# A change to a kernel

A Trainium2 kernel in raw Bass. Each change is traced through the code before it is run; then its result is given, and at the end why.

## The inputs

From the reference program:

~~~python
kernel_name = 'mk_adaln_attn_ffn_d1_seqx_r8_6647e6'
~~~

The reference program's inputs, by name, type and shape:

~~~text
x: float32 [4, 256, 128]
fside_Bx1x1024x16_0: float32 [4, 1, 128, 16]
cond_1024: float32 [4, 128]
L0_cond_W: float32 [128, 128]
L0_cond_fc_bias: float32 [128]
L0_attn_Wq: float32 [128, 1024]
L0_attn_Wkv: float32 [128, 2048]
L0_attn_Wo: float32 [1024, 128]
L0_attn_bo: float32 [128]
L0_attn_rel_emb: float32 [129, 64]
L0_cond2_W_z: float32 [128, 128]
L0_cond2_U_z: float32 [128, 128]
L0_cond2_C_z: float32 [128, 128]
L0_cond2_b_z: float32 [128]
L0_cond2_W_r: float32 [128, 128]
L0_cond2_U_r: float32 [128, 128]
L0_cond2_C_r: float32 [128, 128]
L0_cond2_b_r: float32 [128]
L0_cond2_W: float32 [128, 128]
L0_cond2_U: float32 [128, 128]
L0_cond2_C: float32 [128, 128]
L0_cond2_b: float32 [128]
L0_ffn_gate_w: float32 [8, 128]
L0_ffn_w_gate: float32 [8, 64, 128]
L0_ffn_w_up: float32 [8, 64, 128]
L0_ffn_w_down: float32 [8, 128, 64]
~~~

## The kernel

This version passes the check below. Parts that the changes do not touch are left out, as marked.

~~~python
from contextlib import ExitStack
import concourse.bass as bass
from concourse import mybir
F32 = mybir.dt.float32
F16 = mybir.dt.float16
BF16 = mybir.dt.bfloat16
U32 = mybir.dt.uint32
ALU = mybir.AluOpType
ACT = mybir.ActivationFunctionType
B, T, D = 4, 256, 128
RANK = 16
HEADS, DH = 16, 64
PAIRS = HEADS // 2
INNER = HEADS * DH
POS = 64
RELS = 2 * POS + 1
SCALE = DH ** -0.5
EXPERTS, HID = 8, 64
LOWEST = 3.0e38
SPLIT = 4096.0
CT = 32
CHUNKS = T // CT
ROWS = CT * B
UNITS = CHUNKS * 4 * B
QUADS = UNITS // 4
EW = T + CT - 1
PITCH = EW + 1
E_RING, SKEW_RING, POS_RING, Q_RING, Z_RING = 3, 4, 12, 8, 3
LEAD = 22
PREP_LEAD = 32
PROJ_LAG = 17
WIDE = 60
FILLER = 512
TILES = B * T // 128
JOBS = (("q", 0, 0), ("q", 1, 1), ("rel", 0, 2), ("k", 0, 3), ("k", 1, 0), ("A", 0, 1), ("A", 1, 2), ("R", 0, 7), ("R", 1, 6),
        ("A", 2, 3), ("A", 3, 0), ("R", 2, 5), ("R", 3, 2), ("R", 4, 7), ("R", 5, 6),
        ("v", 0, 3), ("v", 1, 0), ("y", 0, 5), ("y", 1, 2), ("B", 0, 7), ("B", 1, 6), ("B", 2, 3), ("B", 3, 0))
TILE_AT = (209, 217, 225, 230, 235, 242, 247, T)
FFN_PE = {0: (0, 1), 1: (2, 3), 2: (4, 5), 3: (6, 7), 4: (8,), 10: (19,), 11: (21,), 12: (23, 24), 13: (25, 27), 14: (28,)}
FFN_DVE = {1: (2,), 2: (4, 6), 3: (8,), 4: (11,), 10: (17,)}
FFN_ACT = {2: (6,), 4: (10,), 5: (14,), 11: (22,), 12: (26,), 15: (30,)}
LAST_DVE = {1: (2,), 2: (4, 6), 3: (8,), 4: (10, 12), 10: (18, 20)}
FFN_LEN = 16
GM_WHOLE, AH_WHOLE = range(TILES - 1), range(TILES - 2)
F_BANKS = ((4, 7), (2, 3), (5, 0))
W_AT = 194
SEED_AT = 22
AHEAD = 6
PAST = 2 * (UNITS - LEAD)
def build(nc, x, side, cond, w_cond, fc_bias, wq, wkv, wo, bo, rel,
          w_z, u_z, c_z, b_z, w_r, u_r, c_r, b_r, w_c, u_c, c_c, b_c,
          gate_w, w_gate, w_up, w_down, out):
    with ExitStack() as ctx:
        def sb(name, shape, dt=F32):
            return ctx.enter_context(nc.sbuf_tensor(name, shape, dt))
        def sem(name):
            return ctx.enter_context(nc.semaphore(name))
        bank = [ctx.enter_context(nc.psum_tensor(f"bank{i}", [128, 512], F32)) for i in range(8)]
        skew = nc.dram_tensor("skew", (SKEW_RING, 128, 4, PITCH), F32, kind="Internal").ap()
        ident = sb("ident", [128, 128])
        flip = sb("flip", [128, 128])
        iota = sb("iota", [128, EXPERTS])
        zeros = sb("zeros", [128, 512], F16)
        x_nat = sb("x_nat", [128, B * T // 128, D])
# ... lines 65 to 74 left out
        wc = sb("wc", [128, 3, D])
        gate_nat = sb("gate_nat", [EXPERTS, D])
        ffn_nat = sb("ffn_nat", [128, 3, 512])
        xT = sb("xT", [128, B * T])
# ... lines 79 to 111 left out
        trz = sb("trz", [128, 2, 2, B])
        st = {n: sb(n, [128, 2, WIDE if dt == F16 else B], dt) for n, dt in (
            ("hh", F32), ("q8", F32), ("b1", F16), ("b8", F32), ("b2", F16), ("z8", F32), ("g8", F32))}
        h0 = sb("h0", [128, 1, B])
        hist = sb("hist", [128, T, B])
        ffnT = sb("ffnT", [128, 3, 512])
        gateT = sb("gateT", [128, EXPERTS])
        lg = sb("lg", [128, 3, EXPERTS])
        top = sb("top", [128, 3, 8])
        idx = sb("idx", [128, 3, 8], U32)
        idxf = sb("idxf", [128, 3])
        rw = sb("rw", [128, 3])
        rw2 = sb("rw2", [128, 3])
        act_pad = sb("act_pad", [128, 1])
        pad = sb("pad", [128, 4])
        mask = sb("mask", [128, 3, EXPERTS])
        gm = sb("gm", [128, EXPERTS, HID])
        sg = sb("sg", [128, 2, EXPERTS, HID])
        aT = sb("aT", [128, 4, 128])
        y_out = sb("y_out", [128, D])
        ld = {n: sem(f"ld_{n}") for n in ("x", "cond", "rel", "wq", "wkv", "wo", "gru", "ffn")}
        consts, zeros_ok = sem("consts"), sem("zeros_ok")
        setup_pe, setup_act, setup_dve = sem("setup_pe"), sem("setup_act"), sem("setup_dve")
        job_pe, job_act, job_dve = sem("job_pe"), sem("job_act"), sem("job_dve")
        yc_ok, far_done, far_ok = sem("yc_ok"), sem("far_done"), sem("far_ok")
        vb_done, vb_ok, u_self, u_ok = sem("vb_done"), sem("vb_ok"), sem("u_self"), sem("u_ok")
# ... lines 138 to 152 left out
        lg_ok, top_ok, idx_ok, idxf_ok, rwt_ok, mask_ok = (sem(n) for n in ("lg_ok", "top_ok", "idx_ok", "idxf_ok", "rwt_ok", "mask_ok"))
        gm_ok, sg_ok, ah_ok, aT_ok, y_ok = (sem(n) for n in ("gm_ok", "sg_ok", "ah_ok", "aT_ok", "y_ok"))
        stored = sem("stored")
        block = ctx.enter_context(nc.Block())
# ... lines 157 to 163 left out
        def job_heads(kind, a):
            if kind == "R":
                return [a % 2 + 2 * h for h in range(3 * (a // 2), min(PAIRS, 3 * (a // 2) + 3))]
            return [a % 2 + 2 * h for h in range(4 * (a // 2), 4 * (a // 2) + 4)]
        def job_move(copy, kind, a, src):
# ... lines 169 to 174 left out
            heads = job_heads(kind, a)
            n = RELS if kind == "R" else D
            return copy({"A": qk, "R": qr, "B": vo}[kind][:, heads[0]:heads[-1] + 1:2, :],
                        src[:, 0:n * len(heads)].rearrange("p (h d) -> p h d", d=n))
        def x_bank(duo):
            return bank[1] if duo < PREP_LEAD // 2 and duo % 2 else bank[4]
        def window(q):
            c0 = q // 4 * CT
            return max(0, c0 - CT), max(0, CT - c0), min(2 * POS, EW + CT - c0)
        def e_move(copy, duo):
            q, h = duo // 2, 2 * (duo % 2)
            at, k0, k1 = window(q)
            return copy(e_sb[:, q % E_RING, h:h + 2, at:at + k1 - k0],
                        x_bank(duo)[:, 0:256].rearrange("p (h k) -> p h k", h=2)[:, :, k0:k1])
        def fill_left(copy, q, h0_, h1):
            left = window(q)[0]
            return copy(e_sb[:, q % E_RING, h0_:h1, 0:left],
                        far[:, q // 4, 4 * (q % 4) + h0_:4 * (q % 4) + h1].unsqueeze(2).broadcast_to([128, h1 - h0_, left]))
        def fill_right(copy, q):
            right = EW - window(q)[0] - window(q)[2] + window(q)[1]
            return copy(e_sb[:, q % E_RING, :, EW - right:EW],
                        e_sb[:, q % E_RING, :, EW - right - 1:EW - right].broadcast_to([128, 4, right]))
        def q_move(copy, duo):
            q, h = duo // 2, 2 * (duo % 2)
            return copy(qp3[:, q % Q_RING, :, h:h + 2], x_bank(duo)[:, 256:512].rearrange("p (h n) -> p n h", h=2))
        def tiles_at(t, of):
            for tau in range(TILES):
                for k in of.get(t - TILE_AT[tau], ()):
                    yield tau, k
        def upto(tau, half, whole):
            before = sum(1 if i in whole else 2 for i in range(tau))
            return before + (1 if tau in whole else half + 1)
        def f_bank(tau, j):
            return bank[F_BANKS[tau % 3][j]]
        def seed(copy, c, gate):
            return copy(pre(gate, c, 0, 128).rearrange("p (t b) -> p t b", b=B), vbias[:, gate:gate + 1, :].broadcast_to([128, CT, B]))
        def by_act(duo):
            return duo // 2 + 1 if duo < PREP_LEAD // 2 else duo + 1 - PREP_LEAD // 4
        def by_dve(duo):
            return min((duo + 1) // 2, PREP_LEAD // 4)
        def s_bank(n):
            return bank[7] if n < LEAD and n % 2 else bank[2]
        def t_bank(n):
            return bank[0] if n < LEAD - 1 and n % 2 else bank[3]
        def z_part(n):
            return bank[6][:, 256:384] if n < LEAD - 2 else bank[3][:, 256:384]
        def pre(gate, c, k, n=B):
            if gate == 1:
                return bank[1][:, c % 2 * 128 + k * B:c % 2 * 128 + k * B + n]
            return bank[6 if c % 2 else 0][:, gate * 128 + k * B:gate * 128 + k * B + n]
        @block.sync
        def _(sp):
            sp.dma_start(x_nat[:, :, :], x.rearrange("b (a p) d -> p (b a) d", p=128)).then_inc(ld["x"], 16)
            sp.dma_start(f_nat[:, :, :], side.rearrange("b a p r -> p (b a) r")).then_inc(ld["cond"], 16)
            for e in range(2):
                sp.dma_start(rel_nat[:, e, :], rel[0:128, :]).then_inc(ld["rel"], 16)
                sp.dma_start(relT[e * DH:(e + 1) * DH, 2 * POS:RELS], rel[2 * POS:RELS, :].rearrange("a d -> d a")).then_inc(ld["rel"], 16)
            sp.wait_ge(ld["wkv"], 16)
            sp.dma_start(wo_sb[:, :, :], wo.rearrange("(u p) d -> p u d", p=128)).then_inc(ld["wo"], 16)
            sp.dma_start(cols[:, 1:2], col(bo)).then_inc(ld["gru"], 16)
            for k, (w_, u_, c_, b_) in enumerate(((w_r, u_r, c_r, b_r), (w_z, u_z, c_z, b_z), (w_c, u_c, c_c, b_c))):
                sp.dma_start(cols[:, k + 2:k + 3], col(b_)).then_inc(ld["gru"], 16)
                sp.dma_start(wc[:, k, :], c_).then_inc(ld["gru"], 16)
                sp.dma_start(wx[:, k, :], w_).then_inc(ld["gru"], 16)
                sp.dma_start(wu[:, k, :], u_).then_inc(ld["gru"], 16)
            def load_ffn():
                sp.dma_start(gate_nat[:, :], gate_w).then_inc(ld["ffn"], 16)
                for j, w_ in enumerate((w_gate, w_up)):
                    sp.dma_start(ffn_nat[:, j, :].rearrange("p (a d) -> p a d", a=4),
                                 w_.rearrange("e n d -> (e n) d").rearrange("(a p) d -> p a d", p=128)).then_inc(ld["ffn"], 16)
                sp.dma_start(ffn_nat[:, 2, :].rearrange("p (e n) -> p e n", e=EXPERTS),
                             w_down.rearrange("e d n -> d e n")).then_inc(ld["ffn"], 16)
            def skew_quad(q):
                sp.wait_ge(e_act, by_act(2 * q + 1))
                sp.wait_ge(e_dve, by_dve(2 * q + 1))
                sp.wait_ge(fill_ok, min(q + 1, PREP_LEAD // 4))
                if q >= PREP_LEAD // 4:
                    sp.wait_ge(fill_act, 2 * (q - PREP_LEAD // 4) + 2)
                for n in range(4 * (q - SKEW_RING), 4 * (q - SKEW_RING) + 4):
                    if n >= 0:
                        sp.wait_ge(pos_in[n % POS_RING], 16 * (n // POS_RING + 1))
                sp.dma_start(skew[q % SKEW_RING, :, :, 0:EW], e_sb[:, q % E_RING, :, 0:EW]).then_inc(e_stored[q % SKEW_RING], 16)
            def unskew_unit(n):
                q, b = n // 4, n % 4
                if b == 0:
                    sp.wait_ge(e_stored[q % SKEW_RING], 16 * (q // SKEW_RING + 1))
                if n >= POS_RING:
                    sp.wait_ge(s_ready, n - POS_RING + 1)
                src = skew[q % SKEW_RING]
                src = bass.AP(tensor=src.tensor, offset=src.offset + b * CT * 4 * PITCH + CT - 1,
                              ap=[[4 * PITCH - 1, CT], [PITCH, 4], [1, T]])
                sp.dma_start(pos[:, n % POS_RING, :], src).then_inc(pos_in[n % POS_RING], 16)
            def store(tau):
                sp.wait_ge(y_ok, tau + 1)
                sp.dma_start(out[:, tau * CT:(tau + 1) * CT, :].rearrange("b t d -> t b d"), y_out[:, :]).then_inc(stored, 16)
            for q in range(QUADS):
                if q < 2 or q > AHEAD:
                    skew_quad(q)
                if 1 <= q < AHEAD:
                    skew_quad(q + 1)
                for b in range(4):
                    unskew_unit(4 * q + b)
                if q == AHEAD:
                    load_ffn()
            for tau in range(TILES):
                store(tau)
            sp.wait_ge(stored, 16 * TILES)
        @block.gpsimd
        def _(pool):
            pool.memset(ident[:, :], 0.0).then_inc(consts, 1)
            pool.memset(flip[:, :], 0.0).then_inc(consts, 1)
            pool.wait_ge(consts, 2)
            pool.affine_select(out=ident[:, :], in_=ident[:, :], compare_op=ALU.not_equal, fill=1.0,
                               base=0, pattern=[[-1, 128]], channel_multiplier=1).then_inc(consts, 1)
            pool.affine_select(out=flip[:, :], in_=flip[:, :], compare_op=ALU.not_equal, fill=1.0,
                               base=-127, pattern=[[1, 128]], channel_multiplier=1).then_inc(consts, 1)
            for e in range(EXPERTS):
                pool.memset(iota[:, e:e + 1], float(e))
            pool.wait_ge(setup_act, 6)
            for c in range(CHUNKS):
                pool.tensor_copy(yc[:, c, :, :], yT[:, :].rearrange("p (b t) -> p b t", b=B)[:, :, c * CT:(c + 1) * CT]).then_inc(yc_ok, 1)
            def fill(q):
                if q >= E_RING:
                    pool.wait_ge(e_stored[(q - E_RING) % SKEW_RING], 16 * ((q - E_RING) // SKEW_RING + 1))
                pool.wait_ge(e_act, by_act(2 * q + 1))
                pool.wait_ge(e_dve, by_dve(2 * q + 1))
                fill_right(pool.tensor_copy, q).then_inc(fill_ok, 1)
            for q in range(4):
                fill(q)
            pool.wait_ge(ld["gru"], 208)
            pool.tensor_copy(parts[:, 0, :], wu[:, 0, :]).then_inc(u_self, 1)
            pool.wait_ge(u_self, 1)
            pool.tensor_tensor(up32[:, :], wu[:, 0, :], parts[:, 0, :], ALU.subtract).then_inc(u_self, 1)
            pool.wait_ge(u_self, 2)
            pool.tensor_copy(parts[:, 1, :], up32[:, :]).then_inc(u_self, 1)
            pool.wait_ge(u_self, 3)
            pool.tensor_tensor(parts[:, 2, :], up32[:, :], parts[:, 1, :], ALU.subtract).then_inc(u_self, 1)
            for j in range(2):
                pool.tensor_scalar(u32[:, j, :], wu[:, j, :], 0.5 / SPLIT, None, ALU.mult).then_inc(u_ok, 1)
            pool.tensor_scalar(uc[:, :], wu[:, 2, :], 0.25 / SPLIT, None, ALU.mult).then_inc(u_ok, 1)
            pool.wait_ge(u_self, 4)
            pool.tensor_scalar(uw[:, :, :], parts[:, :, :], -0.25 / SPLIT, None, ALU.mult).then_inc(u_ok, 1)
            for q in range(4, PREP_LEAD // 4):
                fill(q)
        @block.tensor
        def _(pe):
            def mm(o, w_, x_, start=True, stop=True):
                return pe.matmul(o, w_, x_, start=start, stop=stop, skip_group_check=True)
            def free(j):
                at_bank = JOBS[j][2]
                for last in range(j):
                    if JOBS[last][2] == at_bank and last % 2 == 0:
                        pe.wait_ge(job_act, last // 2 + 1)
                    elif JOBS[last][2] == at_bank:
                        pe.wait_ge(job_dve, last // 2 + 1)
            def job(j):
# ... lines 331 to 333 left out
                if kind in ("q", "k", "v"):
                    w_ = wq_sb if kind == "q" else wkv_sb
                    at = (4 * a + (PAIRS if kind == "v" else 0)) * 128
                    for i in range(4):
                        ins = pe.transpose(o[:, i * 128:(i + 1) * 128], w_[:, at + i * 128:at + (i + 1) * 128], ident[:, :])
                elif kind == "rel":
                    ins = pe.transpose(o[:, 0:128], rel_nat[:, :, :].rearrange("p a d -> p (a d)"), flip[:, :])
# ... lines 341 to 394 left out
            def prep(m):
                c, h, duo, e = m // HEADS, m % HEADS, m // 2, m % 2
                if e == 0:
                    before = duo - 2 if duo <= PREP_LEAD // 2 else duo - 1
                    if before >= 0 and (before % 2 == 0 or before >= PREP_LEAD // 2):
                        pe.wait_ge(e_act, by_act(before))
                        pe.wait_ge(q_act, by_act(before))
                    elif before >= 0:
                        pe.wait_ge(e_dve, by_dve(before))
                        pe.wait_ge(q_dve, by_dve(before))
                    if h == 0:
                        pe.wait_ge(yc_ok, c + 1)
                o = x_bank(duo)
                _, k0, k1 = window(m // 4)
                if e == 0:
                    mm(o[:, 0:256].rearrange("p (h k) -> p h k", h=2)[:, :, k0:k1], yc2[:, c, :], qr[:, h:h + 2, k0:k1])
                else:
                    for j in range(2):
                        ins = mm(o[:, 256 + j * 128:256 + (j + 1) * 128], qk[:, h - 1 + j, :], yc2[:, c, :])
                    ins.then_inc(pr_done, 1)
            def scores(n):
                q, b = n // 4, n % 4
                pe.wait_ge(q_act, by_act(2 * q + 1))
                pe.wait_ge(q_dve, by_dve(2 * q + 1))
                if n >= 2:
                    pe.wait_ge(s_ready, n - 1 if n <= LEAD else n)
                mm(s_bank(n)[:, 0:T], qp2[:, q % Q_RING, b, :], yT[:, b * T:(b + 1) * T]).then_inc(s_done, 1)
            def transposes(n):
                pe.wait_ge(pn_ok, n + 1)
                if n < LEAD - 1 and n >= 2:
                    pe.wait_ge(pt_ok, n - 1)
                if n >= LEAD - 1:
# ... lines 427 to 438 left out
            def project(m):
                q, h = m // 4, m % HEADS
                if m % 4 == 0:
                    pe.wait_ge(z_ok, m + 4)
                if h == 0 and m:
                    pe.wait_ge(x1_ready, m // HEADS)
                mm(bank[5][:, 0:128], vo[:, h, :], z2[:, q % Z_RING, m % 4, :], start=(h == 0), stop=(h == HEADS - 1)).then_inc(pj_done, 1)
# ... lines 446 to 503 left out
                if n >= 1:
                    transposes(n - 1)
                if n == 6:
                    pe.wait_ge(vb_ok, 1)
                if n >= 6:
                    project(n - 6)
            def spare(t):
                if t <= W_AT + 16:
                    return bank[6]
                if t < TILE_AT[1]:
                    pe.wait_ge(s_ready, UNITS)
                    return bank[2]
                for tau in range(TILES - 1):
                    u = t - TILE_AT[tau]
                    if u >= 13 and (tau + 3 >= TILES or t < TILE_AT[tau + 3]):
                        pe.wait_ge(aT_ok, 2 * tau + 2)
                        return f_bank(tau, 0)
                    if 5 <= u < 10:
                        pe.wait_ge(gm_ok, upto(tau, 1, GM_WHOLE))
                        return f_bank(tau, 0)
                return None
            def filler(t, n=FILLER):
                free = spare(t)
                if free is not None:
                    mm(free[:, 0:n], uw[:, 0, :], zeros[:, 0:n])
            def gate_input(c, gate):
                mm(pre(gate, c, 0, 128), wx[:, gate, :], x1f[:, c * 128:(c + 1) * 128], start=False)
            pe.wait_ge(e_act, PREP_LEAD // 4)
# ... lines 532 to 539 left out
            def weights(t):
                first = {W_AT: 0, W_AT + 2: 2, W_AT + 6: 4}.get(t)
                if first is not None:
                    j = first // 2
                    if j == 0:
                        pe.wait_ge(ld["ffn"], 64)
                        pe.wait_ge(e_act, by_act(UNITS // 2 - 1))
                        pe.wait_ge(q_act, by_act(UNITS // 2 - 1))
                    if j == 2:
                        pe.wait_ge(w_ok, 2)
                    for k in range(4):
                        ins = pe.transpose(bank[(4, 7)[j % 2]][:, k * 128:(k + 1) * 128], ffn_nat[:, j, k * 128:(k + 1) * 128], ident[:, :])
                    ins.then_inc(w_done, 1)
                if t == W_AT + 8:
                    pe.wait_ge(w_ok, 4)
                    pe.transpose(bank[7][:, 0:EXPERTS], gate_nat[:, :], ident[0:EXPERTS, 0:EXPERTS]).then_inc(w_done, 1)
                return 2 if first is not None else 0
            def tile_stage(tau, k):
                rows = slice(tau * 128, (tau + 1) * 128)
                f1, f2 = f_bank(tau, 0), f_bank(tau, 1)
                if k == 0:
                    pe.wait_ge(w_ok, 7)
                    pe.wait_ge(d8_ok, (tau + 1) * CT + 1)
                    if tau == 1:
                        pe.wait_ge(z_ok, UNITS)
                        pe.wait_ge(s_ready, UNITS)
                    if tau == 2:
                        pe.wait_ge(x1_ready, CHUNKS)
                        pe.wait_ge(hh_ok, T - CT)
                    if tau >= 3:
                        pe.wait_ge(y_ok, tau - 2)
                    mm(f2[:, 0:EXPERTS], hf[:, rows], gateT[:, :]).then_inc(lg_done, 1)
                if 1 <= k < 5:
                    q = k - 1
                    if q == 0 and tau >= 3:
                        pe.wait_ge(aT_ok, 2 * tau - 4)
                    ins = mm(f1[:, q * 128:(q + 1) * 128], hf[:, rows], ffnT[:, 0, q * 128:(q + 1) * 128])
                    if q == 3:
                        ins.then_inc(g_done, 1)
                if 5 <= k < 9:
                    q = k - 5
                    if q == 0:
                        pe.wait_ge(lg_ok, tau + 1)
                    ins = mm(f2[:, q * 128:(q + 1) * 128], hf[:, rows], ffnT[:, 1, q * 128:(q + 1) * 128])
                    if q == 3:
                        ins.then_inc(u_done, 1)
                if k in (19, 21):
                    half = (k - 19) // 2
                    pe.wait_ge(ah_ok, upto(tau, half, AH_WHOLE))
                    for q in range(2 * half, 2 * half + 2):
                        ins = pe.transpose(f1[:, q * 128:(q + 1) * 128], sg[:, tau % 2, 2 * q:2 * q + 2, :].rearrange("p e n -> p (e n)"), ident[:, :])
                    ins.then_inc(at_done, 1)
                if k == 23:
                    pe.wait_ge(ah_ok, upto(tau, 1, AH_WHOLE))
                    mm(f2[:, 0:D], x1f[:, rows], ident[:, :], stop=False)
                if k in (24, 25, 27, 28):
                    q = (24, 25, 27, 28).index(k)
                    pe.wait_ge(aT_ok, 2 * tau + 1 + q // 2)
                    ins = mm(f2[:, 0:D], aT[:, q, :], ffnT[:, 2, q * 128:(q + 1) * 128], start=False, stop=(q == 3))
                    if q == 3:
                        ins.then_inc(y_done, 1)
            def between(t):
                s, there = (t - 1) // 2, 0
                if t % 2 == 1 and LEAD + s < UNITS:
                    scores(LEAD + s)
                    there += 2
                elif t and t % 2 == 0 and PREP_LEAD + s < UNITS:
                    prep(PREP_LEAD + s)
                    there += 2
                there += weights(t)
                for tau, k in list(tiles_at(t - 1, FFN_PE))[1:]:
                    tile_stage(tau, k)
                    there += k > 0
                if t:
                    for _ in range(2 - there):
                        filler(t)
            def beside(t):
                s, there = t // 2, 0
                if t % 2 == 0 and LEAD + s - 2 < UNITS:
                    values(LEAD + s - 2)
                    there += 2
# ... lines 621 to 623 left out
                        there += 1
                    if s == 0:
                        project(PROJ_LAG - 1)
                    if PROJ_LAG + s < UNITS:
                        project(PROJ_LAG + s)
                        there += 1
                if t == 6:
                    pe.wait_ge(z_ok, LEAD - 2)
                    mm(bank[6][:, :], uw[:, 0, :], zeros[:, :]).then_inc(bits6_set, 1)
                for tau, k in list(tiles_at(t, FFN_PE))[:1]:
                    tile_stage(tau, k)
                    there += k > 0
                if t >= PAST:
                    for _ in range(1 - there):
                        filler(t)
                    filler(t, FILLER // 2)
            for t in range(T):
                c, k = divmod(t, CT)
                now, before = t % 2, 1 - t % 2
                d8 = hist[:, t - 1:t, :] if t else h0[:, :, :]
                between(t)
                if t:
                    pe.wait_ge(hh_ok, t)
                if k == CT - 1 and c + 1 < CHUNKS:
                    pe.wait_ge(x1_ready, c + 2)
                    gate_input(c + 1, 0)
                pe.wait_ge(b1_ok, t + 1)
                for j in range(3):
                    mm(pre(0, c, k, WIDE), uw[:, j, :], st["b1"][:, before, :], start=False)
                pe.wait_ge(b2_ok, t + 1)
                for j in range(2):
                    mm(pre(0, c, k, WIDE), uw[:, j, :], st["b2"][:, before, :], start=False)
                pe.wait_ge(g8_ok, t + 1)
                mm(pre(0, c, k), u32[:, 0, :], st["g8"][:, before, :], start=False).then_inc(r_pre, 1)
                if k == CT - 1 and c + 1 < CHUNKS:
                    gate_input(c + 1, 1)
                if t == 0:
                    gate_input(c, 1)
                if k == SEED_AT + 5 and c + 1 < CHUNKS:
                    pe.wait_ge(seed_ok, c + 2)
                pe.wait_ge(d8_ok, t + 1)
                mm(pre(1, c, k), u32[:, 1, :], d8, start=False).then_inc(z_pre, 1)
                beside(t)
                if k == CT - 1 and c + 1 < CHUNKS:
                    gate_input(c + 1, 2)
                pe.wait_ge(q8_ok, t + 1)
                mm(pre(2, c, k), uc[:, :], st["q8"][:, now, :], start=False).then_inc(c_pre, 1)
            for tau, k in list(tiles_at(T - 1, FFN_PE))[1:]:
                tile_stage(tau, k)
            for t in range(T, T + FFN_LEN):
                for tau, k in tiles_at(t, FFN_PE):
                    tile_stage(tau, k)
        @block.scalar
        def _(act):
            act.dma_start(w_nat[:, :], w_cond).then_inc(ld["cond"], 16)
            act.dma_start(cond_nat[:, :], cond).then_inc(ld["cond"], 16)
            act.dma_start(cols[:, 0:1], col(fc_bias)).then_inc(ld["cond"], 16)
            act.dma_start(wq_sb[:, :], wq).then_inc(ld["wq"], 16)
            act.dma_start(wkv_sb[:, :], wkv).then_inc(ld["wkv"], 16)
            cp = lambda o, i: act.activation(o, i, ACT.Copy)
            def job(j):
                kind, a, at_bank = JOBS[j]
                act.wait_ge(job_pe, j + 1)
                job_move(cp, kind, a, bank[at_bank]).then_inc(job_act, 1)
# ... lines 688 to 700 left out
            def move_e(duo):
                q = duo // 2
                act.wait_ge(pr_done, duo + 1)
                if q >= E_RING:
                    act.wait_ge(e_stored[(q - E_RING) % SKEW_RING], 16 * ((q - E_RING) // SKEW_RING + 1))
                e_move(cp, duo).then_inc(e_act, 1)
            def move_q(duo):
                q = duo // 2
                act.wait_ge(pr_done, duo + 1)
                if q >= Q_RING:
                    act.wait_ge(s_done, 4 * (q - Q_RING) + 4)
                q_move(cp, duo).then_inc(q_act, 1)
            def fill(q, second):
                if not second:
                    act.wait_ge(e_stored[(q - E_RING) % SKEW_RING], 16 * ((q - E_RING) // SKEW_RING + 1))
                act.wait_ge(far_ok, 1)
                if window(q)[2] + window(q)[0] - window(q)[1] >= EW:
                    ins = fill_left(cp, q, 2 if second else 0, 4 if second else 2)
                elif second:
                    act.wait_ge(e_act, by_act(2 * q + 1))
                    ins = fill_right(cp, q)
                else:
                    ins = fill_left(cp, q, 0, 4)
                ins.then_inc(fill_act, 1)
            def exps(n):
                act.wait_ge(s_ready, n + 1)
                if n >= 2:
                    act.wait_ge(t_done, n - 1)
                act.activation(p_sb[:, n % 2, :], s_sb[:, n % 2, :], ACT.Exp, bias=nmax[:, n % 8:n % 8 + 1], scale=-1.0,
                               accum_out=rsum[:, n % 8:n % 8 + 1]).then_inc(p_ready, 1)
            def move_pt(n):
                act.wait_ge(t_done, n + 1)
                act.wait_ge(v_done, n - 1)
                cp(pt_sb[:, n % 2, :], t_bank(n)[:, 0:T]).then_inc(pt_ok, 1)
            def move_z(n):
                q, b = n // 4, n % 4
                act.wait_ge(v_done, n + 1)
                if b == 0 and q >= Z_RING:
                    act.wait_ge(pj_done, 4 * (q - Z_RING) + 4)
                cp(z_sb[:, q % Z_RING, :, b, :], z_part(n).rearrange("p (t h) -> p h t", h=4)).then_inc(z_ok, 1)
            def move_eq(duo):
                move_e(duo)
                move_q(duo)
# ... lines 744 to 756 left out
            for n in range(LEAD):
                exps(n)
                if n < PREP_LEAD - HEADS and n % 4 == 1:
                    move_e((HEADS + n) // 2)
                    move_q((HEADS + n) // 2)
# ... lines 762 to 768 left out
            def weights(t):
                if (t - W_AT) % 2 == 0 and 0 <= t - W_AT < 12:
                    i = (t - W_AT) // 2
                    j, half = i // 2, i % 2
                    part = slice(half * 256, half * 256 + 256)
                    act.wait_ge(w_done, j + 1)
                    act.activation(ffnT[:, j, part], bank[(4, 7)[j % 2]][:, part], ACT.Copy, scale=1.0 if j == 2 else 0.5 / SPLIT).then_inc(w_ok, 1)
                if t == W_AT + 12:
                    act.wait_ge(w_done, 4)
                    act.activation(gateT[:, :], bank[7][:, 0:EXPERTS], ACT.Copy, scale=0.5 / SPLIT).then_inc(w_ok, 1)
            def tile_stage(tau, k):
                if k == 6:
                    act.wait_ge(top_ok, tau + 1)
                    act.activation(rw[:, tau % 3:tau % 3 + 1], top[:, tau % 3, 0:1], ACT.Tanh, scale=0.5).then_inc(rwt_ok, 1)
                if k in (10, 14):
                    half = (k - 10) // 4
                    act.wait_ge(gm_ok, upto(tau, half, GM_WHOLE))
                    if tau >= 2:
                        act.wait_ge(at_done, 2 * tau - 2)
                    act.activation(sg[:, tau % 2, 4 * half:4 * half + 4, :], gm[:, 4 * half:4 * half + 4, :], ACT.Silu).then_inc(sg_ok, 1)
                if k in (22, 26):
                    half = (k - 22) // 4
                    act.wait_ge(at_done, 2 * tau + half + 1)
                    act.wait_ge(y_done, tau)
                    if half == 0:
                        act.wait_ge(at_done, 2 * tau + 2)
                    cp(aT[:, 2 * half:2 * half + 2, :].rearrange("p a n -> p (a n)"),
                       f_bank(tau, 0)[:, half * 256:(half + 1) * 256]).then_inc(aT_ok, 1)
                if k == 30:
                    act.wait_ge(y_done, tau + 1)
                    if tau:
                        act.wait_ge(stored, 16 * tau)
                    cp(y_out[:, :], f_bank(tau, 1)[:, 0:D]).then_inc(y_ok, 1)
            for t in range(T):
                (s, odd), (c, k) = divmod(t, 2), divmod(t, CT)
                if t and not odd and LEAD + s - 1 < UNITS:
                    exps(LEAD + s - 1)
                if odd:
                    if LEAD + s - 2 < UNITS:
                        move_z(LEAD + s - 2)
                    if s and s % 2 == 0 and PREP_LEAD + s - 1 < UNITS:
                        move_q((PREP_LEAD + s - 1) // 2)
                    if s % 4 == 3 and PREP_LEAD + s < UNITS:
                        fill((PREP_LEAD + s) // 4, False)
                    if s % 4 == 1 and PREP_LEAD // 4 < (PREP_LEAD + s) // 4 <= QUADS:
                        fill((PREP_LEAD + s) // 4 - 1, True)
                now = t % 2
                act.wait_ge(r_pre, t + 1)
                act.activation(trz[:, now, 0, :], pre(0, c, k), ACT.Tanh, scale=0.5).then_inc(tr_ok, 1)
                act.wait_ge(z_pre, t + 1)
                act.activation(trz[:, now, 1, :], pre(1, c, k), ACT.Tanh, scale=0.5).then_inc(tz_ok, 1)
                if odd and LEAD + s - 1 < UNITS:
                    move_pt(LEAD + s - 1)
                if not odd and s and s % 2 == 0 and PREP_LEAD + s - 1 < UNITS:
                    move_e((PREP_LEAD + s - 1) // 2)
                if c + 1 < CHUNKS and k in (SEED_AT, SEED_AT + 4):
                    if t == SEED_AT:
                        act.wait_ge(bits6_set, 1)
                    ins = seed(cp, c + 1, 0 if k == SEED_AT else 1)
                    if k == SEED_AT + 4:
                        ins.then_inc(seed_ok, 1)
                if c + 1 < CHUNKS and k == SEED_AT - 4:
                    if t == SEED_AT - 4:
                        act.wait_ge(bits6_set, 1)
                    seed(cp, c + 1, 2)
                weights(t)
                for tau, k_ in tiles_at(t, FFN_ACT):
                    tile_stage(tau, k_)
                act.wait_ge(c_pre, t + 1)
                act.activation(st["hh"][:, now, :], pre(2, c, k), ACT.Tanh).then_inc(hh_ok, 1)
            for t in range(T, T + FFN_LEN):
                for tau, k in tiles_at(t, FFN_ACT):
                    tile_stage(tau, k)
        @block.vector
        def _(dve):
            cp = dve.tensor_copy
            stt = dve.scalar_tensor_tensor
            def job(j):
                kind, a, at_bank = JOBS[j]
                dve.wait_ge(job_pe, j + 1)
                job_move(cp, kind, a, bank[at_bank]).then_inc(job_dve, 1)
# ... lines 850 to 882 left out
            def normalize(n):
                dve.wait_ge(p_ready, n + 1)
                dve.reciprocal(rinv[:, n % 8:n % 8 + 1], rsum[:, n % 8:n % 8 + 1]).then_inc(rinv_ok, 1)
                dve.wait_ge(rinv_ok, n + 1)
                dve.tensor_scalar(p_sb[:, n % 2, :], p_sb[:, n % 2, :], rinv[:, n % 8:n % 8 + 1], None, ALU.mult).then_inc(pn_ok, 1)
            def move_pt(n):
                dve.wait_ge(t_done, n + 1)
                if n >= 2:
                    dve.wait_ge(v_done, n - 1)
                cp(pt_sb[:, n % 2, :], t_bank(n)[:, 0:T]).then_inc(pt_ok, 1)
            def residual(c):
                dve.wait_ge(pj_done, (c + 1) * HEADS)
                dve.wait_ge(ld["gru"], 208)
                stt(x1T[:, c * CT:(c + 1) * CT, :].rearrange("p t b -> p b t"), bank[5][:, 0:128].rearrange("p (b t) -> p b t", b=B),
                    cols[:, 1:2], xT[:, :].rearrange("p (b t) -> p b t", b=B)[:, :, c * CT:(c + 1) * CT],
                    ALU.add, ALU.add).then_inc(x1_ready, 1)
# ... lines 899 to 913 left out
            for n in range(LEAD):
# ... lines 915 to 917 left out
                if n >= 1:
                    normalize(n - 1)
                if n < PREP_LEAD - HEADS and n % 4 == 3:
                    move_eq((HEADS + n) // 2)
            move_pt(LEAD - 2)
            residual(0)
            def tile_stage(tau, k):
                at = tau % 3
                f1, f2 = (f_bank(tau, j)[:, :].rearrange("p (e n) -> p e n", e=EXPERTS) for j in range(2))
                if k == 2:
                    dve.wait_ge(lg_done, tau + 1)
                    cp(lg[:, at, :], f_bank(tau, 1)[:, 0:EXPERTS]).then_inc(lg_ok, 1)
                if k == 4:
                    dve.wait_ge(lg_ok, tau + 1)
                    dve.memset(pad[:, 2:3], 0.0)
                    dve.max(top[:, at, :], lg[:, at, :]).then_inc(top_ok, 1)
                if k == 6:
                    dve.wait_ge(top_ok, tau + 1)
                    dve.memset(pad[:, 2:3], 0.0)
                    dve.max_index(idx[:, at, :], top[:, at, :], lg[:, at, :]).then_inc(idx_ok, 1)
                if k == 8:
                    dve.wait_ge(idx_ok, tau + 1)
                    cp(idxf[:, at:at + 1], idx[:, at, 0:1])
                    dve.wait_ge(rwt_ok, tau + 1)
                    dve.tensor_scalar(rw2[:, at:at + 1], rw[:, at:at + 1], 0.5, 0.5, ALU.mult, ALU.add).then_inc(idxf_ok, 1)
                    dve.wait_ge(idxf_ok, tau + 1)
                    dve.tensor_scalar(mask[:, at, :], iota[:, :], idxf[:, at:at + 1], rw2[:, at:at + 1], ALU.is_equal, ALU.mult).then_inc(mask_ok, 1)
                if k in (10, 11, 12):
                    part = slice(0, 8) if k == 11 else slice(2 * k - 20, 2 * k - 16)
                    n = part.stop - part.start
                    dve.wait_ge(mask_ok, tau + 1)
                    dve.wait_ge(g_done, tau + 1)
                    if tau:
                        dve.wait_ge(sg_ok, 2 * tau)
                    dve.tensor_tensor(gm[:, part, :], f1[:, part, :], mask[:, at, part].unsqueeze(2).broadcast_to([128, n, HID]),
                                      ALU.mult).then_inc(gm_ok, 1)
                if k in (17, 18, 20):
                    part = slice(0, 8) if k == 17 else slice(2 * k - 36, 2 * k - 32)
                    dve.wait_ge(u_done, tau + 1)
                    dve.wait_ge(sg_ok, 2 * tau + part.stop // 4)
                    stt(sg[:, tau % 2, part, :], f2[:, part, :], rw2[:, at:at + 1], sg[:, tau % 2, part, :], ALU.mult,
                        ALU.mult).then_inc(ah_ok, 1)
            dve.wait_ge(gru_init, 1)
            for t in range(T):
                (s, odd), (c, k) = divmod(t, 2), divmod(t, CT)
                now = t % 2
                if odd:
                    if LEAD + s < UNITS:
                        sums(LEAD + s)
                else:
                    if LEAD + s - 1 < UNITS:
                        normalize(LEAD + s - 1)
                    if k == CT - 2 and c + 1 < CHUNKS:
                        residual(c + 1)
                for tau, k_ in tiles_at(t, FFN_DVE):
                    tile_stage(tau, k_)
                d8 = hist[:, t - 1:t, :].rearrange("p a b -> p (a b)") if t else h0[:, 0, :]
                new = {n: a[:, now, 0:B] for n, a in st.items()}
                tr, tz = trz[:, now, 0, :], trz[:, now, 1, :]
                dve.wait_ge(tr_ok, t + 1)
                dve.wait_ge(d8_ok, t + 1)
                stt(new["q8"], tr, 1.0, d8, ALU.add, ALU.mult).then_inc(q8_ok, 1)
                dve.wait_ge(tz_ok, t + 1)
                dve.tensor_scalar(new["z8"], tz, 1.0, SPLIT, ALU.add, ALU.mult).then_inc(z8_ok, 1)
                stt(new["b8"], tz, -1.0, d8, ALU.add, ALU.mult).then_inc(b8_ok, 1)
                stt(new["b1"], tz, -1.0, d8, ALU.add, ALU.mult).then_inc(b1_ok, 1)
                dve.wait_ge(b8_ok, t + 1)
                dve.wait_ge(b1_ok, t + 2)
                dve.tensor_tensor(new["b2"], new["b8"], new["b1"], ALU.subtract).then_inc(b2_ok, 1)
                dve.wait_ge(hh_ok, t + 1)
                dve.wait_ge(z8_ok, t + 1)
                dve.tensor_tensor(new["g8"], new["z8"], new["hh"], ALU.mult).then_inc(g8_ok, 1)
                dve.wait_ge(g8_ok, t + 2)
                stt(hist[:, t:t + 1, :].rearrange("p a b -> p (a b)"), new["b8"], -0.5, new["g8"], ALU.mult, ALU.add).then_inc(d8_ok, 1)
            for t in range(T, T + FFN_LEN):
                for tau, k in tiles_at(t, LAST_DVE):
                    tile_stage(tau, k)
_INS = ['x', 'fside_Bx1x1024x16_0', 'cond_1024', 'L0_cond_W', 'L0_cond_fc_bias', 'L0_attn_Wq', 'L0_attn_Wkv', 'L0_attn_Wo',
        'L0_attn_bo', 'L0_attn_rel_emb', 'L0_cond2_W_z', 'L0_cond2_U_z', 'L0_cond2_C_z', 'L0_cond2_b_z', 'L0_cond2_W_r',
        'L0_cond2_U_r', 'L0_cond2_C_r', 'L0_cond2_b_r', 'L0_cond2_W', 'L0_cond2_U', 'L0_cond2_C', 'L0_cond2_b',
        'L0_ffn_gate_w', 'L0_ffn_w_gate', 'L0_ffn_w_up', 'L0_ffn_w_down']
def kernel(**inputs):
    import numpy as _np
    import concourse.bacc as _bacc
    from concourse import mybir as _mybir
# ... lines 1003 to 1005 left out
    for name in _INS:
        a = _np.ascontiguousarray(inputs[name])
        arrays[f"in_{name}"] = a
        args.append(nc.dram_tensor(f"in_{name}", a.shape, _mybir.dt.from_np(a.dtype), kind="ExternalInput").ap())
    out = nc.dram_tensor("out", (B, T, D), _mybir.dt.float32, kind="ExternalOutput").ap()
# ... lines 1011 to 1014 left out
~~~

## The check

Each version is built for the chip and then run in the instruction-level simulator with its race detector on. The run must end, and the outputs must be finite and agree with the reference within bounds. A version can fail by a data race, a semaphore race, a deadlock, NaN or inf, wrong values, a read of memory that it has not written, or a refusal by the build. The simulator fills memory that was never written with NaN and refuses most reads of bytes that still belong to an earlier tile.

## Change 1, to the kernel above

~~~diff
--- before.py
+++ after.py
@@ -35,13 +35,35 @@
 JOBS = (("q", 0, 0), ("q", 1, 1), ("rel", 0, 2), ("k", 0, 3), ("k", 1, 0), ("A", 0, 1), ("A", 1, 2), ("R", 0, 7), ("R", 1, 6),
         ("A", 2, 3), ("A", 3, 0), ("R", 2, 5), ("R", 3, 2), ("R", 4, 7), ("R", 5, 6),
         ("v", 0, 3), ("v", 1, 0), ("y", 0, 5), ("y", 1, 2), ("B", 0, 7), ("B", 1, 6), ("B", 2, 3), ("B", 3, 0))
-TILE_AT = (209, 217, 225, 230, 235, 242, 247, T)
-FFN_PE = {0: (0, 1), 1: (2, 3), 2: (4, 5), 3: (6, 7), 4: (8,), 10: (19,), 11: (21,), 12: (23, 24), 13: (25, 27), 14: (28,)}
-FFN_DVE = {1: (2,), 2: (4, 6), 3: (8,), 4: (11,), 10: (17,)}
-FFN_ACT = {2: (6,), 4: (10,), 5: (14,), 11: (22,), 12: (26,), 15: (30,)}
-LAST_DVE = {1: (2,), 2: (4, 6), 3: (8,), 4: (10, 12), 10: (18, 20)}
+PE_BETWEEN = {210: ((0, 0),), 212: ((0, 1), (0, 2)), 213: ((0, 3), (0, 4)), 214: ((0, 5), (0, 6)), 215: ((0, 7), (0, 8)), 217: ((1, 0),),
+    218: ((1, 1), (1, 2)), 219: ((0, 19), (1, 4)), 220: ((0, 21), (0, 23)), 221: ((1, 6), (1, 7)), 222: ((0, 24), (0, 25)),
+    224: ((0, 28), (1, 8)), 225: ((2, 0),), 226: ((1, 19), (2, 2)), 227: ((2, 4), (2, 5)), 228: ((1, 21), (1, 23)), 229: ((2, 8), (3, 0)),
+    230: ((1, 25), (3, 1)), 231: ((1, 28), (3, 2)), 232: ((3, 4), (3, 5)), 233: ((2, 19), (3, 7)), 234: ((4, 0),), 235: ((2, 21), (2, 23)),
+    236: ((4, 3), (4, 4)), 237: ((2, 25), (4, 5)), 238: ((2, 28), (4, 6)), 239: ((4, 8),), 240: ((5, 0),), 241: ((5, 2), (5, 3)),
+    242: ((3, 19), (3, 21)), 243: ((5, 5), (5, 6)), 244: ((3, 25), (4, 19)), 245: ((3, 28), (4, 21)), 246: ((5, 7), (5, 8)), 247: ((6, 0),),
+    248: ((4, 25), (6, 1)), 249: ((4, 28), (6, 2)), 250: ((6, 4), (6, 5)), 251: ((6, 7), (6, 8)), 253: ((5, 19), (5, 21)),
+    255: ((5, 25), (6, 19)), 256: ((5, 28), (6, 21)), 259: ((6, 25),), 260: ((6, 28),)}
+PE_BESIDE = {218: ((1, 3),), 220: ((1, 5),), 222: ((0, 27),), 225: ((2, 1),), 226: ((2, 3),), 227: ((2, 6),), 228: ((2, 7),),
+    229: ((1, 24),), 230: ((1, 27),), 231: ((3, 3),), 232: ((3, 6),), 233: ((3, 8),), 234: ((4, 1),), 235: ((4, 2),), 236: ((2, 24),),
+    237: ((2, 27),), 238: ((4, 7),), 240: ((5, 1),), 241: ((5, 4),), 242: ((3, 23),), 243: ((3, 24),), 244: ((3, 27),), 245: ((4, 23),),
+    247: ((4, 24),), 248: ((4, 27),), 249: ((6, 3),), 250: ((6, 6),), 253: ((5, 23),), 254: ((5, 24),), 255: ((5, 27),),
+    256: ((6, 23), (7, 0), (7, 1)), 257: ((7, 2), (7, 3)), 258: ((6, 24), (7, 4), (7, 5)), 259: ((6, 27), (7, 6), (7, 7)), 260: ((7, 8),),
+    266: ((7, 19),), 267: ((7, 21),), 268: ((7, 23), (7, 24)), 269: ((7, 25), (7, 27)), 270: ((7, 28),)}
+DVE_AT = {213: ((0, 2), (0, 4)), 214: ((0, 6),), 215: ((0, 8),), 216: ((0, 10),), 217: ((0, 12), (1, 2)), 218: ((0, 18),), 219: ((0, 20),),
+    220: ((1, 4), (1, 6)), 221: ((1, 8),), 223: ((1, 10),), 224: ((1, 12),), 225: ((1, 18), (2, 2)), 226: ((2, 4), (2, 6)), 227: ((1, 20),),
+    228: ((2, 8),), 229: ((2, 10), (3, 2)), 230: ((2, 12),), 231: ((3, 4), (3, 6)), 232: ((2, 18),), 233: ((3, 8),), 234: ((2, 20), (4, 2)),
+    235: ((3, 11),), 236: ((4, 4), (4, 6)), 237: ((4, 8),), 238: ((4, 11),), 240: ((5, 2), (5, 4)), 241: ((3, 17),), 242: ((5, 6),),
+    243: ((4, 17),), 244: ((5, 8),), 245: ((5, 11),), 247: ((6, 2), (6, 4)), 248: ((6, 6),), 249: ((6, 8),), 250: ((6, 11),),
+    252: ((5, 17),), 254: ((6, 17),), 257: ((7, 2),), 258: ((7, 4), (7, 6)), 259: ((7, 8),), 260: ((7, 10), (7, 12)),
+    266: ((7, 18), (7, 20))}
+ACT_AT = {214: ((0, 6),), 217: ((0, 10),), 218: ((0, 14),), 221: ((0, 22), (1, 6)), 222: ((0, 26),), 224: ((1, 10),), 225: ((0, 30),),
+    226: ((1, 14),), 227: ((2, 6),), 229: ((1, 22),), 230: ((1, 26),), 231: ((2, 10),), 232: ((1, 30), (3, 6)), 233: ((2, 14),),
+    236: ((2, 22),), 237: ((2, 26), (4, 6)), 238: ((3, 10),), 239: ((2, 30),), 240: ((3, 14),), 241: ((4, 10),), 242: ((4, 14),),
+    243: ((3, 22), (5, 6)), 244: ((3, 26),), 246: ((3, 30),), 247: ((4, 22),), 248: ((4, 26), (6, 6)), 249: ((5, 10),), 250: ((4, 30),),
+    251: ((5, 14),), 252: ((6, 10),), 253: ((6, 14),), 254: ((5, 22),), 255: ((5, 26),), 257: ((5, 30),), 258: ((6, 22), (7, 6)),
+    259: ((6, 26),), 260: ((7, 10),), 261: ((6, 30), (7, 14)), 267: ((7, 22),), 268: ((7, 26),), 271: ((7, 30),)}
 FFN_LEN = 16
-GM_WHOLE, AH_WHOLE = range(TILES - 1), range(TILES - 2)
+WHOLE = range(3, TILES - 1)
 F_BANKS = ((4, 7), (2, 3), (5, 0))
 W_AT = 194
 SEED_AT = 22
@@ -197,13 +219,11 @@
         def q_move(copy, duo):
             q, h = duo // 2, 2 * (duo % 2)
             return copy(qp3[:, q % Q_RING, :, h:h + 2], x_bank(duo)[:, 256:512].rearrange("p (h n) -> p n h", h=2))
-        def tiles_at(t, of):
-            for tau in range(TILES):
-                for k in of.get(t - TILE_AT[tau], ()):
-                    yield tau, k
-        def upto(tau, half, whole):
-            before = sum(1 if i in whole else 2 for i in range(tau))
-            return before + (1 if tau in whole else half + 1)
+        def step_of(tau, k, *tables):
+            return next(t for table in tables for t in table if (tau, k) in table[t])
+        def upto(tau, half):
+            before = sum(1 if i in WHOLE else 2 for i in range(tau))
+            return before + (1 if tau in WHOLE else half + 1)
         def f_bank(tau, j):
             return bank[F_BANKS[tau % 3][j]]
         def seed(copy, c, gate):
@@ -510,16 +530,17 @@
             def spare(t):
                 if t <= W_AT + 16:
                     return bank[6]
-                if t < TILE_AT[1]:
+                if t < step_of(1, 1, PE_BETWEEN):
                     pe.wait_ge(s_ready, UNITS)
                     return bank[2]
                 for tau in range(TILES - 1):
-                    u = t - TILE_AT[tau]
-                    if u >= 13 and (tau + 3 >= TILES or t < TILE_AT[tau + 3]):
+                    last_gm = step_of(tau, 11 if tau in WHOLE else 12, DVE_AT)
+                    then = step_of(tau + 3, 1, PE_BETWEEN, PE_BESIDE) if tau + 3 < TILES else T
+                    if step_of(tau, 26, ACT_AT) < t < then:
                         pe.wait_ge(aT_ok, 2 * tau + 2)
                         return f_bank(tau, 0)
-                    if 5 <= u < 10:
-                        pe.wait_ge(gm_ok, upto(tau, 1, GM_WHOLE))
+                    if last_gm < t < step_of(tau, 19, PE_BETWEEN):
+                        pe.wait_ge(gm_ok, upto(tau, 1))
                         return f_bank(tau, 0)
                 return None
             def filler(t, n=FILLER):
@@ -585,12 +606,12 @@
                         ins.then_inc(u_done, 1)
                 if k in (19, 21):
                     half = (k - 19) // 2
-                    pe.wait_ge(ah_ok, upto(tau, half, AH_WHOLE))
+                    pe.wait_ge(ah_ok, upto(tau, half))
                     for q in range(2 * half, 2 * half + 2):
                         ins = pe.transpose(f1[:, q * 128:(q + 1) * 128], sg[:, tau % 2, 2 * q:2 * q + 2, :].rearrange("p e n -> p (e n)"), ident[:, :])
                     ins.then_inc(at_done, 1)
                 if k == 23:
-                    pe.wait_ge(ah_ok, upto(tau, 1, AH_WHOLE))
+                    pe.wait_ge(ah_ok, upto(tau, 1))
                     mm(f2[:, 0:D], x1f[:, rows], ident[:, :], stop=False)
                 if k in (24, 25, 27, 28):
                     q = (24, 25, 27, 28).index(k)
@@ -607,7 +628,7 @@
                     prep(PREP_LEAD + s)
                     there += 2
                 there += weights(t)
-                for tau, k in list(tiles_at(t - 1, FFN_PE))[1:]:
+                for tau, k in PE_BETWEEN.get(t, ()):
                     tile_stage(tau, k)
                     there += k > 0
                 if t:
@@ -630,7 +651,7 @@
                 if t == 6:
                     pe.wait_ge(z_ok, LEAD - 2)
                     mm(bank[6][:, :], uw[:, 0, :], zeros[:, :]).then_inc(bits6_set, 1)
-                for tau, k in list(tiles_at(t, FFN_PE))[:1]:
+                for tau, k in PE_BESIDE.get(t, ()):
                     tile_stage(tau, k)
                     there += k > 0
                 if t >= PAST:
@@ -668,10 +689,8 @@
                     gate_input(c + 1, 2)
                 pe.wait_ge(q8_ok, t + 1)
                 mm(pre(2, c, k), uc[:, :], st["q8"][:, now, :], start=False).then_inc(c_pre, 1)
-            for tau, k in list(tiles_at(T - 1, FFN_PE))[1:]:
-                tile_stage(tau, k)
             for t in range(T, T + FFN_LEN):
-                for tau, k in tiles_at(t, FFN_PE):
+                for tau, k in PE_BETWEEN.get(t, ()) + PE_BESIDE.get(t, ()):
                     tile_stage(tau, k)
         @block.scalar
         def _(act):
@@ -782,7 +801,7 @@
                     act.activation(rw[:, tau % 3:tau % 3 + 1], top[:, tau % 3, 0:1], ACT.Tanh, scale=0.5).then_inc(rwt_ok, 1)
                 if k in (10, 14):
                     half = (k - 10) // 4
-                    act.wait_ge(gm_ok, upto(tau, half, GM_WHOLE))
+                    act.wait_ge(gm_ok, upto(tau, half))
                     if tau >= 2:
                         act.wait_ge(at_done, 2 * tau - 2)
                     act.activation(sg[:, tau % 2, 4 * half:4 * half + 4, :], gm[:, 4 * half:4 * half + 4, :], ACT.Silu).then_inc(sg_ok, 1)
@@ -812,6 +831,8 @@
                         fill((PREP_LEAD + s) // 4, False)
                     if s % 4 == 1 and PREP_LEAD // 4 < (PREP_LEAD + s) // 4 <= QUADS:
                         fill((PREP_LEAD + s) // 4 - 1, True)
+                for tau, k_ in ACT_AT.get(t, ()):
+                    tile_stage(tau, k_)
                 now = t % 2
                 act.wait_ge(r_pre, t + 1)
                 act.activation(trz[:, now, 0, :], pre(0, c, k), ACT.Tanh, scale=0.5).then_inc(tr_ok, 1)
@@ -832,12 +853,10 @@
                         act.wait_ge(bits6_set, 1)
                     seed(cp, c + 1, 2)
                 weights(t)
-                for tau, k_ in tiles_at(t, FFN_ACT):
-                    tile_stage(tau, k_)
                 act.wait_ge(c_pre, t + 1)
                 act.activation(st["hh"][:, now, :], pre(2, c, k), ACT.Tanh).then_inc(hh_ok, 1)
             for t in range(T, T + FFN_LEN):
-                for tau, k in tiles_at(t, FFN_ACT):
+                for tau, k in ACT_AT.get(t, ()):
                     tile_stage(tau, k)
         @block.vector
         def _(dve):
@@ -969,7 +988,7 @@
                         normalize(LEAD + s - 1)
                     if k == CT - 2 and c + 1 < CHUNKS:
                         residual(c + 1)
-                for tau, k_ in tiles_at(t, FFN_DVE):
+                for tau, k_ in DVE_AT.get(t, ()):
                     tile_stage(tau, k_)
                 d8 = hist[:, t - 1:t, :].rearrange("p a b -> p (a b)") if t else h0[:, 0, :]
                 new = {n: a[:, now, 0:B] for n, a in st.items()}
@@ -990,7 +1009,7 @@
                 dve.wait_ge(g8_ok, t + 2)
                 stt(hist[:, t:t + 1, :].rearrange("p a b -> p (a b)"), new["b8"], -0.5, new["g8"], ALU.mult, ALU.add).then_inc(d8_ok, 1)
             for t in range(T, T + FFN_LEN):
-                for tau, k in tiles_at(t, LAST_DVE):
+                for tau, k in DVE_AT.get(t, ()):
                     tile_stage(tau, k)
 _INS = ['x', 'fside_Bx1x1024x16_0', 'cond_1024', 'L0_cond_W', 'L0_cond_fc_bias', 'L0_attn_Wq', 'L0_attn_Wkv', 'L0_attn_Wo',
         'L0_attn_bo', 'L0_attn_rel_emb', 'L0_cond2_W_z', 'L0_cond2_U_z', 'L0_cond2_C_z', 'L0_cond2_b_z', 'L0_cond2_W_r',
~~~

### Trace

1. The hunks, in order.
 - Constants: `TILE_AT`, `FFN_*`, `LAST_DVE` give way to absolute tables `PE_BETWEEN`, `PE_BESIDE`, `DVE_AT`, `ACT_AT`; `WHOLE = range(3, 7)` replaces `GM_WHOLE` and `AH_WHOLE`.
 - Helpers: `step_of` is new, `upto` loses its third argument (`gm_ok`, `ah_ok` counts).
 - `spare`: filler banks (2, 4, 5) now come from `step_of`.
 - PE stages 19, 21, 23: `ah_ok` counts.
 - `between`, `beside`, PE tail: new table lookups, banks 0, 2, 3, 4, 5, 7.
 - ACT: `gm_ok` count; tile stages move from after `weights(t)` to before `act.wait_ge(r_pre, t + 1)`; tail lookup.
 - DVE: lookup in the main loop and in the tail.
 No buffer, shape or semaphore is added. `gm` stays one buffer `[128, EXPERTS, HID]`.

2. Do the counts of `upto` match the tables? `DVE_AT` gives tiles 0, 1, 2 and 7 stages 10, 12, 18, 20 (two increments each on `gm_ok` and `ah_ok`), and tiles 3 to 6 stages 11 and 17 (one each). `WHOLE` is 3..6. `upto(2, 1)` = 4 + 2 = 6, `upto(3, 0)` = 6 + 1 = 7, `upto(7, 1)` = 6 + 4 + 2 = 12. These agree with the increments.

3. Is each cumulative semaphore raised in tile order? Stage 4 on PE (`g_done`) is at 213, 219, 227, 232, 236, 241, 250, 258. Stage 8 (`u_done`) is at 215, 224, 229, 233, 239, 246, 251, 260. Stages 19/21 (`at_done`) run 219/220, 226/228, 233/235, 242/242, 244/245, 253/253, 255/256, 266/267. Stage 28 (`y_done`) is at 224, 231, 238, 245, 249, 256, 260, 270. All rise with the tile, so no increment of one tile stands in for another.

4. PSUM reuse. (3,0) at 229 waits `y_ok` 1, raised by (0,30) at ACT 225; (4,0) at 234 waits for (1,30) at 232; (5,0) at 240 for (2,30) at 239. (3,1) at 230 waits `aT_ok` 2, from (0,26) at 222. (2,0) at 225 needs `x1_ready` 8, whose last increment is `residual(7)` at t = 222, and `hh_ok` 224. (1,0) at 217 needs `z_ok` 128, raised at t = 215. Banks are handed over behind waits.

5. Fillers. For tau 0 the second window is 217 < t < 219 behind `gm_ok` 2, and the first is 222 < t < 230 behind `aT_ok` 2, both on bank 4. At t = 212..217 the filler uses bank 2 behind `s_ready` 128, whose last `sums` is at t = 211; (1,1) follows at 218 on the same queue. At t = 210 two fillers hit bank 6 in `between`, before `z_pre` 211, on which ACT waits before seeding gate 2 at that step. The Trainium skill's TensorE page states that matmuls complete in program order, so this write lies before the seed.

6. What may a table entry wait for without a cycle? DVE's tile stages of step t stand before `stt(new["q8"], ...).then_inc(q8_ok, 1)` of step t. PE ends step t with `pe.wait_ge(q8_ok, t + 1)` and then raises `c_pre`. ACT ends step t with `act.wait_ge(c_pre, t + 1)`. So DVE at step t may wait for ACT entries of step t or lower, never of t + 1 or above. The Trainium skill's PSUM page calls the ScalarE and VectorE queues strict FIFO, so neither engine can slip past a blocked wait.

7. First tiles against that rule. (0,18) at DVE 218 waits `sg_ok` 1, from (0,10) at ACT 217. (0,20) at 219 waits `sg_ok` 2, from (0,14) at 218. (1,10) at 223 waits `sg_ok` 2: met. (1,18) at 225 waits 3, from (1,10) at ACT 224. (2,10) at 229 waits 4, from (1,14) at 226. (2,18) at 232 waits 5, from ACT 231; (2,20) at 234 waits 6, from ACT 233. (3,11) at 235 waits `sg_ok` 6: met at 233. (1,8) at 221 and (4,8) at 237 wait `rwt_ok` from ACT entries of the same step; those sit behind (0,22) and (2,26), which need only PE work of 220 and 235 and earlier `y_done`. No cycle up to 237.

8. Middle trip, tile 4. `DVE_AT` has `238: ((4, 11),)`. Stage 11 executes `if tau: dve.wait_ge(sg_ok, 2 * tau)`, that is `sg_ok >= 8`. The increments are one per Silu: tiles 0..2 give 6, (3,10) gives 7, (3,14) gives 8. `ACT_AT` has `238: ((3, 10),)` and `240: ((3, 14),)`. At ACT step 238 the count reaches 7.
 Can ACT reach step 240? It must first pass `act.wait_ge(c_pre, 239)` at the end of step 238. PE raises that after `pe.wait_ge(q8_ok, 239)`. The 239th `q8_ok` is DVE's step 238 `stt`, queued behind the blocked stage (4,11). The loop closes: DVE waits for ACT's (3,14), ACT waits for PE's `c_pre`, PE waits for DVE's `q8`.

9. Could anything else lift `sg_ok` to 8? The printed increments are only `ACT.Silu).then_inc(sg_ok, 1)`. Stage 17 of tile 3 needs `sg_ok` 2 * 3 + 2 = 8 after tile 3's Silus, so the count has no offset. In the old tables the entries were relative: tile 4's stage 11 was at 235 + 4 = 239, and tile 3's stage 14 at 230 + 5 = 235, well before it. The new entries invert that order, while the wait that protects the single `gm` buffer stays.

10. Later entries, briefly. (5,11) at 245 needs 10, from (4,14) at 242: met. (6,11) at 250 needs 12, from (5,14) at ACT 251: the same inversion again. (7,10) at 260 needs 14, from 253: met. `FFN_LEN` 16 covers the last entry, 271.

11. Weighing. Steps 2 to 5 show no race or wrong count before step 238. The left-out lines of `sums`, `values` and `beside` concern attention work and fillers and do not touch the cycle, whose four waits are all printed. The cycle of step 8 depends on no timing, since a FIFO engine is blocked on an increment that its own next instruction gates. The forecast is a hang at step 238 of the recurrence, DVE being stuck on `sg_ok >= 8` with the count at 7.

Verdict before the run: it deadlocks (chance of passing: 3 in 100).

### Result

The version deadlocked.

~~~text
DeadlockException: Deadlock detected!
simulate(): machine quiescent with 17 timeline(s) still parked — deadlock:
  Core 0: ACT waits for PE, PE waits for DVE, DVE waits for ACT.
  Core 0: ACT is stuck at I-9961 (Activation, kernel.py:857): c_pre (Sem164) is 238 and must be >= 239. PE I-6516 (Matmult, kernel.py:342) would add 1, but PE is stuck at it; 17 more instructions would add to it.
  Core 0: PE is stuck at I-6516 (Matmult, kernel.py:342): q8_ok (Sem168) is 238 and must be >= 239. DVE I-15153 (TensorScalarPtr, kernel.py:998) would add 1, but comes 2 instructions after I-15150, where DVE is stuck; 17 more instructions would add to it.
  Core 0: DVE is stuck at I-15150 (TensorTensor, kernel.py:971): sg_ok (Sem189) is 7 and must be >= 8. ACT I-9973 (Activation, kernel.py:807) would add 1, but comes 7 instructions after I-9961, where ACT is stuck; 8 more instructions would add to it.
  Core 0: PL is stuck at I-15511 (EventSemaphore, just after kernel.py:217): barrier_Pool_Activation_PE_DVE_SP_gather (Sem96) is 0 a
~~~

## Trying a fix

Step 8 found this fault. DVE's I-15150 is (4, 11) of `238`, stuck at `sg_ok` 7 of 8; ACT holds at `c_pre` 238 of 239 and PE at `q8_ok` 238 of 239. Step 10's (6, 11) at 250 repeats it. Both DVE entries must stand no earlier than the previous tile's Silus.

~~~diff
--- before.py
+++ after.py
@@ -53,6 +53,6 @@
     220: ((1, 4), (1, 6)), 221: ((1, 8),), 223: ((1, 10),), 224: ((1, 12),), 225: ((1, 18), (2, 2)), 226: ((2, 4), (2, 6)), 227: ((1, 20),),
     228: ((2, 8),), 229: ((2, 10), (3, 2)), 230: ((2, 12),), 231: ((3, 4), (3, 6)), 232: ((2, 18),), 233: ((3, 8),), 234: ((2, 20), (4, 2)),
-    235: ((3, 11),), 236: ((4, 4), (4, 6)), 237: ((4, 8),), 238: ((4, 11),), 240: ((5, 2), (5, 4)), 241: ((3, 17),), 242: ((5, 6),),
-    243: ((4, 17),), 244: ((5, 8),), 245: ((5, 11),), 247: ((6, 2), (6, 4)), 248: ((6, 6),), 249: ((6, 8),), 250: ((6, 11),),
+    235: ((3, 11),), 236: ((4, 4), (4, 6)), 237: ((4, 8),), 240: ((4, 11), (5, 2), (5, 4)), 241: ((3, 17),), 242: ((5, 6),),
+    243: ((4, 17),), 244: ((5, 8),), 245: ((5, 11),), 247: ((6, 2), (6, 4)), 248: ((6, 6),), 249: ((6, 8),), 251: ((6, 11),),
     252: ((5, 17),), 254: ((6, 17),), 257: ((7, 2),), 258: ((7, 4), (7, 6)), 259: ((7, 8),), 260: ((7, 10), (7, 12)),
     266: ((7, 18), (7, 20))}
~~~

DVE 240 now waits for ACT's (3, 14) of 240, and DVE 251 for (5, 14) of 251; both precede any need of that step's `q8_ok`. The Silus that read the results stay later or level: (4, 10) at 241, (6, 10) at 252. Counts and buffers are unchanged, and `spare` follows the table. The remaining entries trace without a cycle; the risk is a race in an area that the hang hid. Chance of passing: 90 in 100.

The patched version passed the check.

The run confirms that the two moves in `DVE_AT` remove the hang and leave values and races within the check; the patched version was not run on a chip. It cures the fault and adds no wait. It gives up a little of the planned schedule: (4, 11) stands two steps later and (6, 11) one. The run did not test either move alone.

## Why change 1 failed

The rule is that a wait may name only an increment that can be reached without the waiter's own later work. It comes from the code's per-step waits on `q8_ok` and `c_pre` and the tile stage's wait on `sg_ok`, plus in-order queues, which the Trainium skill's PSUM page gives as strict FIFO for ScalarE and VectorE.

In the passing kernel (3,14) came at 230 + 5 = 235 and (4,11) at 235 + 4 = 239. A chip would hang too, since the skill's debugging page names unsatisfiable semaphore waits as a cause; not run.

The trace in hindsight. The forecast of a deadlock was right, and step 8 decided it.

Step 11 is false twice. "whose four waits are all printed": the cycle has three waits, on `sg_ok`, `c_pre` and `q8_ok`. "its own next instruction gates": the message puts the `q8_ok` increment 2 instructions after the stuck one.

Step 10's second inversion was never reached in the failing run. The patched version moves (6,11) to 251, level with (5,14), so it passed with both inversions gone. The deciding steps 6, 8 and 9 used no left-out lines.

To carry over. When a schedule table is rewritten and engines are coupled every step, check for each wait between engines that the releasing entry can be reached without work queued behind the waiting one. Here that means a step not later than the waiting entry's, and within one step a place ahead of the waits that need the waiter's later work; a wait that the old offsets always satisfied may close a cycle.
